# A change to a kernel

A Trainium2 kernel in raw Bass. Each change is traced through the code before it is run; then its result is given, and at the end why.

## The inputs

From the reference program:

~~~python
kernel_name = 'mk_decoder_preln_d2_seqx_r8_6d664f'
~~~

The reference program's inputs, by name, type and shape:

~~~text
x: float32 [2, 512, 128]
ctx_768: float32 [2, 77, 96]
L0_attn_cons_vec: float32 [16]
L0_attn_Wq: float32 [128, 128]
L0_attn_bq: float32 [128]
L0_attn_Wk: float32 [128, 128]
L0_attn_bk: float32 [128]
L0_attn_Wv: float32 [128, 128]
L0_attn_bv: float32 [128]
L0_attn_cg_W: float32 [128, 16]
L0_attn_cg_b: float32 [16]
L0_attn_am_W: float32 [16, 16]
L0_attn_am_b: float32 [16]
L0_attn_ca_Win: float32 [128, 384]
L0_attn_ca_bin: float32 [384]
L0_attn_ca_Wout: float32 [128, 128]
L0_attn_ca_bout: float32 [128]
L0_attn_mc_Win: float32 [128, 384]
L0_attn_mc_bin: float32 [384]
L0_attn_mc_Wout: float32 [128, 128]
L0_attn_mc_bout: float32 [128]
L0_attn_Wo: float32 [128, 128]
L0_attn_bo: float32 [128]
L0_xattn_Wq: float32 [128, 128]
L0_xattn_bq: float32 [128]
L0_xattn_Wk: float32 [96, 128]
L0_xattn_bk: float32 [128]
L0_xattn_Wv: float32 [96, 128]
L0_xattn_bv: float32 [128]
L0_xattn_Wo: float32 [128, 128]
L0_xattn_bo: float32 [128]
L0_ffn_centroids: float32 [8, 128]
L0_ffn_routing_bias: float32 [8]
L0_ffn_Wfc_r: float32 [8, 512, 128]
L0_ffn_Wproj_r: float32 [8, 128, 512]
L0_ffn_Wfc_sh: float32 [2, 512, 128]
L0_ffn_Wproj_sh: float32 [2, 128, 512]
L1_attn_qkv_w: float32 [384, 128]
L1_attn_qkv_b: float32 [384]
L1_attn_proj_w: float32 [128, 128]
L1_attn_proj_b: float32 [128]
L1_xattn_Wq: float32 [128, 128]
L1_xattn_bq: float32 [128]
L1_xattn_Wk: float32 [96, 128]
L1_xattn_bk: float32 [128]
L1_xattn_Wv: float32 [96, 128]
L1_xattn_bv: float32 [128]
L1_xattn_W1: float32 [128, 256]
L1_xattn_b1: float32 [256]
L1_xattn_W2: float32 [256, 128]
L1_xattn_b2: float32 [128]
L1_ffn_Wg: float32 [16, 128]
L1_ffn_W1: float32 [16, 128, 128]
L1_ffn_W2: float32 [16, 64, 128]
L1_ffn_Ws1: float32 [128, 256]
L1_ffn_Ws2: float32 [128, 128]
~~~

## The kernel

This version passes the check below. Parts that the changes do not touch are left out, as marked.

~~~python
from contextlib import ExitStack
import numpy as np
import concourse.bass as bass
from concourse import mybir
F32 = mybir.dt.float32
BF16 = mybir.dt.bfloat16
F32R = mybir.dt.float32r
ALU = mybir.AluOpType
ACT = mybir.ActivationFunctionType
AX = mybir.AxisListType
P = 128
D = 128
NB, S = 2, 512
NT = NB * S // P
TPB = S // P
HALF = 512
CTX_LEN, CTX_D = 77, 96
# ... lines 18 to 21 left out
class Sems:
    def __init__(self, nc, ctx):
        self.nc, self.ctx, self.made = nc, ctx, {}
# ... lines 25 to 28 left out
    def recycle(self, keep=()):
        done = [n for n in self.made if n not in keep]
        self.nc.all_engine_barrier()
        self.nc.clear_and_free_semaphores([self.made.pop(n) for n in done])
        self.nc.all_engine_barrier()
class Chain:
    def __init__(self, eng, sem):
        self.eng, self.sem, self.n = eng, sem, 0
    def __call__(self, ins):
        self.n += 1
        ins.then_inc(self.sem, 1)
        self.eng.wait_ge(self.sem, self.n)
class LayerNorm:
    def __init__(self, K, tag):
        self.K, self.tag = K, tag
        self.stats_done = K.sem(f"{tag}_stats_done")
        self.aggr_done = K.sem(f"{tag}_aggr_done")
        self.var_ready = K.sem(f"{tag}_var_ready")
        self.std_ready = K.sem(f"{tag}_std_ready")
        self.rstd_ready = K.sem(f"{tag}_rstd_ready")
        self.xn_ready = K.sem(f"{tag}_xn_ready")
        self.turned = K.sem(f"{tag}_turned")
        self.h_ready = K.sem(f"{tag}_h_ready")
    def vector(self, dve):
        K, nc = self.K, self.K.nc
        for i in range(NT):
            nc.vector.bn_stats(K.stats[:, i, :], K.x_tok[:, i, :]).then_inc(self.stats_done, 1)
# ... lines 56 to 69 left out
        K, nc = self.K, self.K.nc
# ... lines 71 to 75 left out
        K, nc = self.K, self.K.nc
# ... lines 77 to 80 left out
    def wait(self, eng):
        eng.wait_ge(self.h_ready, 2)
class Job:
    def __init__(self, q, k, v, rows, heads, hd, b, key_tiles, q0, k0, out, scale, width, mparts, after=()):
        self.q, self.k, self.v, self.rows = q, k, v, rows
        self.heads, self.hd, self.b, self.key_tiles, self.q0, self.k0 = heads, hd, b, key_tiles, q0, k0
        self.out, self.scale, self.width, self.mparts = out, scale, width, mparts
        self.after = after
        self.G = len(heads)
        self.keys = sum(n for _, n in key_tiles)
        per = max(1, min(self.G, 512 // self.keys))
        self.a_blocks = [(qt, list(range(j, j + per))) for j in range(0, self.G, per) for qt in range(TPB)]
        self.pairs = [(kt, j) for kt in range(len(key_tiles)) for j in range(0, self.G, 2)]
class Attention:
    A_SLOTS, B_SLOTS, P_SLOTS = 2, 2, 5
    A_BANK, B_BANK, O_BANK, MISC_BANK = 0, 2, 6, 7
    def __init__(self, K, tag, jobs, lead, probs, osb, negmax, prologue=(), extras=None, held=()):
        self.K, self.jobs, self.lead = K, jobs, lead
        self.probs, self.osb, self.negmax = probs, osb, negmax
        self.a_scores_ready = K.sem(f"{tag}_a_scores_ready")
        self.a_max_done = K.sem(f"{tag}_a_max_done")
        self.m_turned = K.sem(f"{tag}_m_turned")
        self.m_first_part = K.sem(f"{tag}_m_first_part")
        self.b_scores_ready = K.sem(f"{tag}_b_scores_ready")
        self.probs_ready = K.sem(f"{tag}_probs_ready")
        self.pv_done = K.sem(f"{tag}_pv_done")
        self.o_evacuated = K.sem(f"{tag}_o_evacuated")
        self.o_turned = K.sem(f"{tag}_o_turned")
        self.sums_inverted = K.sem(f"{tag}_sums_inverted")
        self.misc_read = K.sem(f"{tag}_misc_read")
        self.m_landed = [K.sem(f"{tag}_m_landed{i}") for i in range(lead + 1)]
        self.a_at, self.pair_at, self.pv_at = {}, {}, {}
        self.group_end = []
        a = g = v = 0
        for u, job in enumerate(jobs):
            for i in range(len(job.a_blocks)):
                self.a_at[u, i] = a
                a += 1
            for i, (kt, j) in enumerate(job.pairs):
                self.pair_at[u, i] = g
                g += 1
                if j + 2 >= job.G:
                    self.group_end.append((g - 1, u, kt))
                    self.pv_at[u, kt] = v
                    v += 1
        self.pv_of_pair = [next(n for n, (e, _, _) in enumerate(self.group_end) if e >= i) for i in range(g)]
        self.order = list(prologue)
        self._schedule(extras or {}, held)
        self.free_at, self.count, before = {}, {}, None
        for step in self.order:
            read = self.misc_read_when(step)
            if read:
                self.free_at[step] = (before, read)
                before = read
# ... lines 135 to 139 left out
    def _schedule(self, extras, held):
        order, jobs, lead = self.order, self.jobs, self.lead
# ... lines 142 to 194 left out
        before = self.free_at[step][0]
# ... lines 196 to 207 left out
    def tensor(self, pe):
        K, nc, ps = self.K, self.K.nc, self.K.ps
        for step in self.order:
# ... lines 211 to 239 left out
            elif kind == "B":
                kt, j0 = job.pairs[i]
                g = self.pair_at[u, i]
                if i == 0:
                    pe.wait_ge(self.m_landed[u % (self.lead + 1)], 32 * (u // (self.lead + 1) + 1))
# ... lines 245 to 275 left out
    def vector(self, dve):
        nc, ps = self.K.nc, self.K.ps
        turned = 0
        for step in self.order:
# ... lines 280 to 284 left out
            if kind == "A":
# ... lines 286 to 288 left out
                if i == 0 and u > self.lead:
                    dve.wait_ge(self.m_turned, u - self.lead)
# ... lines 291 to 295 left out
            elif kind == "M":
                slot = u % (self.lead + 1)
                dve.wait_ge(self.m_turned, u + 1)
                if u > self.lead:
                    dve.wait_ge(self.m_landed[slot], 32 * (u // (self.lead + 1)))
                row = ps[0:job.G, self.MISC_BANK, :]
                part = job.mparts[0:job.G, slot, :, :]
                nc.vector.tensor_copy(part[:, 0, :], row).then_inc(self.m_first_part, 1)
                dve.wait_ge(self.m_first_part, u + 1)
                first = part[:, 0, :] if part.dtype == BF16 else as_f32(part[:, 0, :])
                nc.vector.tensor_tensor(part[:, 1, :], row, first, ALU.subtract).then_inc(self.misc_read, 1)
            elif kind == "T":
                dve.wait_ge(self.o_turned, u + 1)
                hd, G, w = job.hd, job.G, job.width
                tile = ps[:, self.MISC_BANK, 0:TPB * G * w].rearrange("p (t j w) -> p t j w", t=TPB, w=w)
                inv = self.K.inv[:, 0:TPB * G].rearrange("p (t j) -> p t j", t=TPB)
                nc.vector.reciprocal(inv, tile[:, :, :, hd]).then_inc(self.sums_inverted, 1)
# ... lines 313 to 343 left out
    def sync(self, sp):
        for step in self.order:
# ... lines 346 to 355 left out
            for part in range(2):
                row = job.rows + part
                dst, src = job.q[row:row + 1, h0:h0 + job.G, job.q0:job.q0 + S], job.mparts[0:job.G, slot, part, :]
                if src.dtype == F32R:
                    dst, src = as_f32(dst), as_f32(src)
                sp.dma_start(dst, src).then_inc(self.m_landed[slot], 16)
class Stacks:
    def __init__(self, K, tag, items, slots, bufs, scratch, bank):
        self.K, self.items, self.slots, self.scratch, self.bank = K, items, slots, scratch, bank
        self.full, self.rest, self.parts = bufs
        self.projected = K.sem(f"{tag}_projected")
        self.gate_done = K.sem(f"{tag}_gate_done")
        self.f_by_act = K.sem(f"{tag}_f_by_act")
        self.f_by_dve = K.sem(f"{tag}_f_by_dve")
        self.part1_done = K.sem(f"{tag}_part1_done")
        self.rest_done = K.sem(f"{tag}_rest_done")
        self.part2_done = K.sem(f"{tag}_part2_done")
        self.part3_done = K.sem(f"{tag}_part3_done")
        self.v_done = K.sem(f"{tag}_v_done")
        self.stored = [K.sem(f"{tag}_stored{i}") for i in range(slots)]
        self.cut = [n for n, it in enumerate(items) if it["kind"] in "qk"]
        self.stacked = [K.sem(f"{tag}_stacked{i}") for i in range(len(self.cut))]
# ... lines 378 to 390 left out
    def stacked_when(self, n):
        it = self.items[n]
        return self.stacked[self._m(n)], 16 * it["parts"]
    def v_when(self, n):
        return self.read_when(n)
# ... lines 396 to 404 left out
    def _slot_free(self, eng, n):
        m = self._m(n)
        if m >= self.slots:
            eng.wait_ge(self.stored[m % self.slots], 16 * (m // self.slots))
    def pe_project(self, pe, n):
        K, nc, it = self.K, self.K.nc, self.items[n]
# ... lines 411 to 416 left out
            last = nc.tensor.matmul(K.ps[:, bank, 0:it["cols"]], it["w"], it["h"][:, it["t0"]:it["t0"] + it["cols"]],
                                    start=True, stop=True)
        last.then_inc(self.projected, 1)
    def act_first(self, act, n):
        K, nc, it = self.K, self.K.nc, self.items[n]
        if it["kind"] == "v":
            return
        cols = it["cols"]
        product = K.ps[:, self.bank(n), 0:cols]
        if it["kind"] == "gate":
# ... lines 427 to 430 left out
            nc.scalar.activation(K.gate[:, 0:cols], product, ACT.Sigmoid, bias=it["bias"]).then_inc(self.gate_done, 1)
# ... lines 432 to 447 left out
    def dve_read(self, dve, n):
        K, nc, it = self.K, self.K.nc, self.items[n]
# ... lines 450 to 458 left out
        elif it.get("gated"):
# ... lines 460 to 462 left out
            cols = it["cols"]
# ... lines 464 to 466 left out
    def gpsimd(self, pool):
        nc = self.K.nc
        for m, n in enumerate(self.cut):
            it = self.items[n]
            slot, cols = m % self.slots, it["cols"]
# ... lines 472 to 487 left out
    def sp_store(self, sp, n):
# ... lines 489 to 491 left out
        m, cols = self._m(n), it["cols"]
# ... lines 493 to 499 left out
        sp.dma_start(self.scratch[m][:, :, 0:cols].rearrange("a p t -> p a t"), parts) \
            .then_inc(self.stored[slot], 16)
    def sp_load(self, sp, n):
# ... lines 503 to 505 left out
        m, cols, np_, hd = self._m(n), it["cols"], it["parts"], it["hd"]
        sp.wait_ge(self.stored[m % self.slots], 16 * (m // self.slots + 1))
        row = 0
        for size in range(np_, 0, -1):
            first = 0 if it["kind"] == "q" else np_ - size
            sp.dma_start(it["stack"][row:row + size * hd, :, it["s0"]:it["s0"] + cols],
                         self.scratch[m][first:first + size, :, 0:cols].rearrange("a (d h) t -> (a d) h t", d=hd)) \
                .then_inc(self.stacked[m], 16)
            row += size * hd
# ... lines 515 to 523 stand in the diff
PASSES = [(HIGH, HIGH), (HIGH, LOW), (LOW, HIGH)]
def as_f32(ap):
    return ap.bitcast(F32)
def three_passes(nc, out, weights, moving, start, stop):
    for i, (a, b) in enumerate(PASSES):
# ... lines 529 to 534 left out
BF16_ONES = float(np.frombuffer(np.array([0x3F803F80], np.uint32).tobytes(), np.float32)[0])
def fill_stack(ops, stack, value):
    flat = stack.rearrange("p h t -> p (h t)").bitcast(F32)
    return ops.memset(flat, BF16_ONES if value else 0.0)
def turn_tiles(nc, pe, K, src, bank0, ready, sem, first=0, count=NT):
    for i in range(first, first + count):
        if ready is not None:
# ... lines 542 to 547 stand in the diff
        K = Kernel()
        K.nc = nc
        K.sem = Sems(nc, ctx)
        def sb(name, shape, dt=F32, where=ctx):
            return where.enter_context(nc.sbuf_tensor(name, shape, dt))
        K.ps = ctx.enter_context(nc.psum_tensor("ps", [P, 8, 512], F32))
        K.x_tok = sb("x_tok", [P, NT, D])
        K.h_ft = sb("h_ft", [P, NB * S])
        K.xn = sb("xn", [P, NT, D])
        K.stats = sb("stats", [P, NT, 6])
        K.mv = sb("mv", [P, NT, 2])
        K.std = sb("std", [P, 3, NT])
        K.ident = sb("ident", [P, P])
        K.inv = sb("inv", [P, 64])
        K.gate = sb("gate", [P, HALF])
# ... lines 563 to 604 stand in the diff
        ws2 = sb("ws2", [P, D])
        xw1 = sb("xw1", [D, 256])
        xw2 = sb("xw2", [P, 2, D])
        keep = ("ffn0_loaded", "rest_loaded", "f1_stored")
# ... lines 609 to 612 left out
        with ExitStack() as st:
            cross_attention_wide(K, sb, st, W, col, row, A, y_ft, tok_a, ft_a,
                                 (wfc, wproj, w1, w2, ws1, ws2, xw1, xw2), ffn0_loaded, rest_loaded)
        K.sem.recycle(keep)
        with ExitStack() as st:
            experts_gelu(K, sb, st, W, routing_b, wfc, wproj, ffn0_loaded, nc)
        K.sem.recycle(keep)
        ffn0.close()
        with ExitStack() as st:
            quantised_attention(K, sb, st, W, col, row, qkv_w, proj_w, tok_a, ft_a, nc)
        K.sem.recycle(keep)
        with ExitStack() as st:
            cross_attention_heads(K, sb, st, W, col, row, y_ft, tok_a, ft_a, xw1, xw2, rest_loaded, nc)
        K.sem.recycle(keep)
        with ExitStack() as st:
            experts_silu(K, sb, st, W, w1, w2, ws1, ws2, out, rest_loaded, nc)
CAUSAL_W = 0.7
# ... lines 630 to 637 stand in the diff
        self.mix_ready = K.sem("mix_ready")
        self.mix_step = K.sem("mix_step")
        self.c_ready = K.sem("c_ready")
        self.bias_added = K.sem("bias_added")
        super().__init__(K, "att0", jobs, lead, *bufs[:3], prologue=prologue, extras=extras, held=held)
        self.mixes = [s for s in self.order if s[0] in "CD"]
        self.mix_at = {s: n + 1 for n, s in enumerate(self.mixes)}
        steps, self.step_at = 0, {}
        for s in self.mixes:
            steps += (s[0], s[2]) in (("C", 1), ("D", 1))
# ... lines 648 to 654 stand in the diff
        return super().misc_read_when(step)
    def read(self, step):
        return self.free_at[step][1]
    def last_turned(self, eng, b, meta):
        u = max(n for n, j in enumerate(self.jobs) if j.b == b and j.meta == meta)
        eng.wait_ge(*self.free_at["T", u, 0][1])
    def extra_tensor(self, pe, step):
# ... lines 662 to 669 stand in the diff
        if kind not in "CD":
            return
        half = slice(b * S, (b + 1) * S)
        self.misc_free(pe, step)
        if i == 0 or (kind, i) == ("C", 2):
            self.last_turned(pe, b, kind == "D")
            src = self.tok_b if i == 0 else self.tok_a
            for t in range(TPB):
                last = nc.tensor.transpose(ps[:, bank, t * P:(t + 1) * P], src[:, b * TPB + t, :], K.ident[:, :])
        elif i == 1:
            pe.wait_ge(*self.read((kind, b, 0)))
            w = self.W["L0_attn_ca_Wout" if kind == "C" else "L0_attn_mc_Wout"]
            last = nc.tensor.matmul(ps[:, bank, :], w[:, :], self.ft_a[:, half], start=True, stop=True)
# ... lines 683 to 690 left out
        kind, b, i = step
# ... lines 692 to 695 left out
        elif kind in "CD" and i == 0:
# ... lines 697 to 701 left out
    def extra_vector(self, dve, step):
        K, nc = self.K, self.K.nc
        kind, b, i = step
        if kind == "P":
            self.stk.dve_read(dve, b)
        if kind not in "CD" or i == 0:
# ... lines 708 to 712 left out
            nc.vector.tensor_scalar(self.c_ft[:, half], product, self.col["L0_attn_ca_bout"], CAUSAL_W, ALU.add,
                                    ALU.mult).then_inc(self.mix_read_dve, 1)
# ... lines 715 to 721 left out
        elif i == 1:
            nc.vector.tensor_scalar(self.ft_a[:, half], product, self.col["L0_attn_mc_bout"], META_W, ALU.add,
                                    ALU.mult).then_inc(self.mix_read_dve, 1)
            dve.wait_ge(*self.read(step))
            nc.vector.scalar_tensor_tensor(out=self.ft_a[:, half], in0=self.c_ft[:, half], scalar=1.0 - META_W,
                                           in1=self.ft_a[:, half], op0=ALU.mult, op1=ALU.add) \
                .then_inc(self.c_ready, 1)
            tiles = K.x_tok[:, b * TPB:(b + 1) * TPB, :]
            nc.vector.tensor_tensor(tiles, tiles, self.row["L0_attn_bo"].unsqueeze(1).broadcast_to([P, TPB, D]),
                                    ALU.add).then_inc(self.bias_added, 1)
        else:
            dve.wait_ge(self.bias_added, b + 1)
            tiles = K.x_tok[:, b * TPB:(b + 1) * TPB, :]
            nc.vector.tensor_tensor(tiles, tiles, product.rearrange("p (t d) -> p t d", d=D),
                                    ALU.add).then_inc(self.mix_read_dve, 1)
    def extra_sync(self, sp, step):
        kind, n, _ = step
        if kind == "Q":
# ... lines 740 to 747 stand in the diff
    k16 = sb("k_gated", [P, 16, T], BF16, st)
    q4 = sb("q_wide", [P, 4, T], F32R, st)
    k4 = sb("k_wide", [P, 4, T], F32R, st)
    v16 = sb("v_gated", [P, NB, TPB, 16, 32], F32, st)
    v4 = sb("v_wide", [P, NB, TPB, 4, 64], F32, st)
    tok_b = sb("tok_b", [P, NT, D], F32, st)
    c_ft = K.xn[:, :, :].rearrange("p t d -> p (t d)")
    gate_bias = sb("gate_bias", [P, 1], F32, st)
    m16 = q16[96:100, 0:3, :].rearrange("p s (a t) -> p s a t", a=2)
    m4 = k16[96:100, 0:6, :].rearrange("p h t -> p (h t)").bitcast(F32R).rearrange("p (s a t) -> p s a t", s=3, a=2)
    items = []
    def q_or_k(kind, w, b, stack, hd, parts, h=None, **more):
        items.append(dict(kind=kind, w=W["L0_attn_" + w][:, :], bias=col["L0_attn_" + w.replace("W", "b")],
                          h=h or K.h_ft, t0=b * S, cols=S, s0=b * S, stack=stack, hd=hd, parts=parts, **more))
    def v_of(w, b, v, hd, h=None, **more):
        items.append(dict(kind="v", w=W["L0_attn_" + w][:, :], bias=row["L0_attn_" + w.replace("W", "b")],
                          h=h or K.h_ft, cols=S, hd=hd, tiles=[(b * S + t * P, P) for t in range(TPB)],
                          dst=lambda t, size: v[0:size, b, t, :, 0:hd], **more))
    wide_q, wide_k = as_f32(q4[:, :, :]), as_f32(k4[:, :, :])
    for b in range(NB):
        items.append(dict(kind="gate", w=W["L0_attn_cg_W"][:, :], bias=gate_bias[:, :], h=K.h_ft, t0=b * S, cols=S))
# ... lines 769 to 780 left out
    scratch = [nc.dram_tensor(f"parts0_{i}", [n, D, S], BF16 if n == 3 else F32).ap() for i, n in enumerate(shapes)]
    PROLOGUE = 4
    stk = Stacks(K, "stk0", items, 2, stack_buffers(sb, "0", 2, st), scratch,
                 lambda n: 2 + n if n < PROLOGUE else Attention.MISC_BANK)
    def jobs_of(kind, b, first):
        out = []
        when = [stk.stacked_when(first), stk.stacked_when(first + 1), stk.v_when(first + 2)]
        for g in range(0, 16, 4) if kind == "gated" else (0, 2):
            if kind == "gated":
                job = Job(q16, k16, v16, 72, list(range(g, g + 4)), 8, b, KEY_TILES, b * S, b * S, tok_a,
                          8.0 ** -0.5, 32, m16, when)
            else:
                job = Job(q4, k4, v4, 96, [g, g + 1], 32, b, KEY_TILES, b * S, b * S, tok_b, 32.0 ** -0.5, 64, m4,
                          when)
            job.meta = kind == "meta"
# ... lines 796 to 806 stand in the diff
            extras.setdefault(at + gap * i + 1, []).append(("Q", first + i, 0))
            extras.setdefault(at + gap * i + 2, []).append(("R", first + i, 0))
    extras = {}
    item_steps(4, 3, 1, extras)
    item_steps(7, 4, 12, extras)
    item_steps(11, 3, 40, extras)
    for i in range(3):
        extras.setdefault(46 + i, []).append(("C", 0, i))
    item_steps(14, 3, 50, extras)
# ... lines 816 to 820 left out
    held = 14
    extras["held", held] = batch1 + [("D", 0, 0), ("D", 0, 1), ("D", 0, 2)]
    extras["end"] = [("D", 1, 0), ("D", 1, 1), ("D", 1, 2)]
    prologue = [("P", n, 0) for n in range(PROLOGUE)]
# ... lines 825 to 858 stand in the diff
        @block.gpsimd
        def _(pool):
            made = Chain(pool, w_ident)
            made(nc.gpsimd.memset(K.ident[:, :], 0.0))
# ... lines 863 to 879 stand in the diff
            pe.wait_ge(gate_sum, 2)
# ... lines 881 to 889 stand in the diff
            summed(nc.vector.tensor_tensor(gate_bias[:, :], gate_bias[:, :], col["L0_attn_cg_b"], ALU.add))
            dve.wait_ge(filled_pool, 6)
            att.vector(dve)
def attention_block(nc, att):
    with nc.Block() as block:
        @block.sync
        def _(sp):
            att.sync(sp)
        @block.scalar
        def _(act):
            att.scalar(act)
        @block.tensor
        def _(pe):
            att.tensor(pe)
        @block.vector
        def _(dve):
            att.vector(dve)
def add_product(nc, dve, K, bank0, bias_row, done, added):
    for b in range(NB):
        tiles = K.x_tok[:, b * TPB:(b + 1) * TPB, :]
# ... lines 910 to 917 left out
def cross_attention_wide(K, sb, st, W, col, row, A, y_ft, tok_a, ft_a, late, ffn0_loaded, rest_loaded):
    nc = K.nc
    wfc, wproj, w1, w2, ws1, ws2, xw1, xw2 = late
    NK = CTX_LEN
# ... lines 922 to 932 left out
    with nc.Block() as block:
# ... lines 934 to 945 left out
            nc.tensor.matmul(K.ps[:, 7, 0:NB * NK], W["L0_xattn_Wk"][:, :], y_ft[:, :], start=True,
                             stop=True).then_inc(n["kv_done"], 1)
# ... lines 948 to 954 left out
                nc.tensor.matmul(K.ps[:, 2 + b, :], W["L0_xattn_Wq"][:, :], K.h_ft[:, b * S:(b + 1) * S],
                                 start=True, stop=True).then_inc(n["q_done"], 1)
# ... lines 957 to 979 left out
        def _(act):
            act.wait_ge(n["kv_done"], 1)
            nc.scalar.activation(kx[:, :], K.ps[:, 7, 0:NB * NK], ACT.Identity,
                                 bias=col["L0_xattn_bk"]).then_inc(n["k_out"], 1)
            ln.scalar(act)
            for b in range(NB):
                act.wait_ge(n["q_done"], b + 1)
                nc.scalar.activation(qx[:, b * S:(b + 1) * S], K.ps[:, 2 + b, :], ACT.Identity,
                                     bias=col["L0_xattn_bq"]).then_inc(n["q_out"], 1)
# ... lines 989 to 995 left out
            for b in range(NB):
                act.wait_ge(n["o_done"], b + 1)
                nc.scalar.copy(ft_a[:, b * S:(b + 1) * S], K.ps[:, 2 + b, :]).then_inc(n["o_out"], 1)
# ... lines 999 to 1024 left out
def top2(nc, dve, K, sb, st, tag, E, keys):
    chain = Chain(dve, K.sem(tag + "_top2"))
# ... lines 1027 to 1045 left out
def experts_gelu(K, sb, st, W, routing_b, wfc, wproj, ffn0_loaded, nc):
# ... lines 1047 to 1081 left out
    def wait_low(eng, m):
        mine = low_by_pool(m)
        eng.wait_ge(n["low_pool" if mine else "low_dve"], sum(low_by_pool(t) == mine for t in range(m + 1)))
    def weighted_tile(m):
        return hid[:, m % SLOTS, :]
    def wait_tile(eng, m):
        if m < SHARED:
            eng.wait_ge(n["gelu_done"], m + 1)
        else:
            eng.wait_ge(n["weighted"], m - SHARED + 1)
# ... lines 1092 to 1098 left out
    def cut_weights_low(eng, ops, k):
        e = order[k]
        if k >= WS:
            eng.wait_ge(n["hid_used"], PER * (k - WS + 1))
        eng.wait_ge(n["w_high"], 2 * (k + 1))
# ... lines 1104 to 1286 left out
def tensor_range(nc, pe_go, pe_done, K, dve, chain, r, bank, row, ident_done=None):
    pass
def quantised_attention(K, sb, st, W, col, row, qkv_w, proj_w, tok_a, ft_a, nc):
    H, hd = 16, 8
    T = NB * S
    ln = LayerNorm(K, "ln3")
    qs = sb("qs_q", [96, H, T], BF16, st)
# ... lines 1294 to 1302 left out
    ones = sb("ones1", [1, P], F32, st)
    sscale = sb("sscale", [P, 1], F32, st)
    before = ExitStack()
# ... lines 1306 to 1329 left out
    def ranged(chain, src, dst):
        chain(nc.vector.tensor_reduce(dst[:, 0:1], src, AX.X, ALU.min))
        return nc.vector.tensor_reduce(dst[:, 1:2], src, AX.X, ALU.max)
    with nc.Block() as block:
        @block.gpsimd
        def _(pool):
            filled = Chain(pool, n["filled"])
# ... lines 1337 to 1343 stand in the diff
            for a in range(4):
                pe.wait_ge(n["w_quant"], a + 1)
                nc.tensor.transpose(K.ps[:, 7, a * P:(a + 1) * P], wq[:, a, :], K.ident[:, :]) \
                    .then_inc(n["w_turned"], 1)
# ... lines 1348 to 1372 left out
        def _(dve):
            chain = Chain(dve, K.sem("q1_chain"))
            for a in range(4):
                src = qkv_w[:, a, :] if a < 3 else proj_w[:, :]
# ... lines 1377 to 1409 left out
            dve.wait_ge(n["filled"], 5)
# ... lines 1411 to 1418 left out
        def _(sp):
            sp.wait_ge(n["filled"], 3)
# ... lines 1421 to 1428 left out
    with ExitStack() as s2:
        mparts = sb("mparts_q", [4, 3, 2, 512], BF16, s2)
        jobs = [Job(qs, ks, v, 72, list(range(g, g + 4)), 8, b, KEY_TILES, b * S, b * S, tok_a, sscale, 32, mparts)
                for b in range(NB) for g in (0, 4, 8, 12)]
        jobs[0].after = [(n["stacked"], 32), (n["v_done"], 2)]
        att = Attention(K, "attq", jobs, 2, *attention_buffers(sb, "q", s2))
        attention_block(nc, att)
    with nc.Block() as block:
        @block.vector
        def _(dve):
            chain = Chain(dve, K.sem("q1_chain2"))
# ... lines 1440 to 1448 left out
        def _(pe):
            spread_pe(pe, 3, 6)
            pe.wait_ge(n["o_quant"], 1)
            turn_tiles(nc, pe, K, tok_a, 0, None, n["o_turned"])
            for i in range(NT):
                if i % TPB == 0:
                    pe.wait_ge(n["o_tok"], i // TPB + 1)
                nc.tensor.matmul(K.ps[:, 2 + i // TPB, P * (i % TPB):P * (i % TPB) + P], ft_a[:, i * P:(i + 1) * P],
                                 wqT[:, 3, :], start=True, stop=True, skip_group_check=True).then_inc(n["y_done"], 1)
        @block.scalar
        def _(act):
            for b in range(NB):
                act.wait_ge(n["o_turned"], TPB * (b + 1))
                nc.scalar.copy(ft_a[:, b * S:(b + 1) * S], K.ps[:, b, :]).then_inc(n["o_tok"], 1)
def cross_attention_heads(K, sb, st, W, col, row, y_ft, tok_a, ft_a, xw1, xw2, rest_loaded, nc):
    H, hd, NK = 16, 8, CTX_LEN
    ln = LayerNorm(K, "ln4")
    qs = sb("qs_x", [96, H, NB * S], BF16, st)
# ... lines 1467 to 1473 stand in the diff
                  tiles=[(b * NK, NK) for b in range(NB)],
                  dst=lambda t, size: v[0:size, t, 0, :, 0:hd])]
    for b in range(NB):
        items.append(dict(kind="q", w=W["L1_xattn_Wq"][:, :], bias=col["L1_xattn_bq"], h=K.h_ft, t0=b * S, cols=S,
                          stack=qs, hd=hd, parts=3, s0=b * S))
    scratch = [nc.dram_tensor(f"partsx_{i}", [3, D, S], BF16).ap() for i in range(3)]
    stk = Stacks(K, "stkx", items, 3, stack_buffers(sb, "x", 3, st), scratch, lambda n: 2 + n)
    every = range(len(items))
    mparts = sb("mparts_x", [4, 5, 2, 512], BF16, st)
# ... lines 1483 to 1501 stand in the diff
            att.sync(sp)
        @block.tensor
        def _(pe):
            for i in range(2):
                stk.pe_project(pe, i)
            ln.tensor(pe)
            ln.wait(pe)
            for i in (2, 3):
                stk.pe_project(pe, i)
            att.tensor(pe)
        @block.scalar
        def _(act):
            stk.act_first(act, 0)
            ln.scalar(act)
            stk.act_second(act, 0)
            for i in (2, 3):
                stk.act_first(act, i)
                stk.act_second(act, i)
            att.scalar(act)
        @block.vector
        def _(dve):
            ln.vector(dve)
            dve.wait_ge(filled, 4)
            stk.dve_read(dve, 1)
            att.vector(dve)
    n = {k: K.sem("x1_" + k) for k in ("o_turned", "o_out", "h_done", "h_out", "y_done", "added")}
    with nc.Block() as block:
        @block.tensor
        def _(pe):
            turn_tiles(nc, pe, K, tok_a, 0, None, n["o_turned"])
            pe.wait_ge(rest_loaded, 16 * 6)
            for b in range(NB):
                pe.wait_ge(n["o_out"], b + 1)
                for f in range(2):
                    nc.tensor.matmul(K.ps[:, 2 + 2 * b + f, :], xw1[:, f * P:(f + 1) * P],
                                     ft_a[:, b * S:(b + 1) * S], start=True, stop=True).then_inc(n["h_done"], 1)
# ... lines 1538 to 1546 left out
        def _(act):
            for b in range(NB):
                act.wait_ge(n["o_turned"], TPB * (b + 1))
                nc.scalar.copy(ft_a[:, b * S:(b + 1) * S], K.ps[:, b, :]).then_inc(n["o_out"], 1)
            for b in range(NB):
                for f in range(2):
                    act.wait_ge(n["h_done"], 2 * b + f + 1)
                    nc.scalar.activation(relu[:, f, b * S:(b + 1) * S], K.ps[:, 2 + 2 * b + f, :], ACT.Relu,
                                         bias=col[("L1_xattn_b1a", "L1_xattn_b1b")[f]]).then_inc(n["h_out"], 1)
# ... lines 1556 to 1690 left out
def _layout(np, I):
    A = {"x": I["x"], "ctx_768": np.transpose(I["ctx_768"], (2, 0, 1)).reshape(CTX_D, NB * CTX_LEN)}
    def column(a):
        return a.reshape(-1, 1)
    def row(a):
# ... lines 1696 to 1728 left out
    pr = np.concatenate([I["L0_ffn_Wproj_r"], I["L0_ffn_Wproj_sh"]])
    A["L0_ffn_Wproj"] = np.transpose(pr.reshape(10, D, 4, P), (3, 0, 2, 1)).reshape(P, 40, D)
    qkv_w, qkv_b = I["L1_attn_qkv_w"], I["L1_attn_qkv_b"]
    A["L1_attn_qkv_w"] = np.concatenate([by_dim(qkv_w[:D].T, 16).T, by_dim(qkv_w[D:2 * D].T, 16).T, qkv_w[2 * D:]])
    A["L1_attn_proj_w"] = I["L1_attn_proj_w"]
    for i, x in enumerate("qkv"):
        b = qkv_b[i * D:(i + 1) * D]
        A[f"L1_attn_b{x}"] = column(b if x == "v" else by_dim(b, 16))
    A["L1_attn_proj_b"] = row(I["L1_attn_proj_b"])
    A["L1_xattn_W1"] = I["L1_xattn_W1"]
    A["L1_xattn_b1a"], A["L1_xattn_b1b"] = column(I["L1_xattn_b1"][:P]), column(I["L1_xattn_b1"][P:])
    A["L1_xattn_W2"] = np.transpose(I["L1_xattn_W2"].reshape(2, P, D), (1, 0, 2))
    A["L1_xattn_b2"] = row(I["L1_xattn_b2"])
    A["L1_ffn_Wg"] = I["L1_ffn_Wg"].T
    w1 = I["L1_ffn_W1"].reshape(8, 2, D, 2, 64)
# ... lines 1744 to 1749 stand in the diff
    import concourse.bacc as _bacc
    from concourse import mybir as _mybir
    from concourse.bass_utils import run_bass_kernel_spmd as _run
    nc = _bacc.Bacc("TRN2", target_bir_lowering=False, num_devices=1)
    laid = _layout(_np, {k: _np.asarray(a) for k, a in inputs.items()})
    arrays, args = {}, {}
    for name, a in laid.items():
        arrays[f"in_{name}_dram"] = a
        args[name] = nc.dram_tensor(f"in_{name}_dram", a.shape, _mybir.dt.from_np(a.dtype),
# ... lines 1759 to 1763 left out
~~~

## The check

Each version is built for the chip and then run in the instruction-level simulator with its race detector on. The run must end, and the outputs must be finite and agree with the reference within bounds. A version can fail by a data race, a semaphore race, a deadlock, NaN or inf, wrong values, a read of memory that it has not written, or a refusal by the build. The simulator fills memory that was never written with NaN and refuses most reads of bytes that still belong to an earlier tile.

## Change 1, to the kernel above

~~~diff
--- before.py
+++ after.py
@@ -515,9 +515,9 @@
 def stack_buffers(sb, tag, slots, where):
     return (sb("full_" + tag, [P, slots, HALF], F32, where), sb("rest_" + tag, [P, slots, HALF], F32, where),
             sb("parts_" + tag, [P, slots, 2 * HALF], F32R, where))
-def clear_v(nc, eng, chain, v, hd):
-    chain(nc.gpsimd.memset(v[:, :, :, :, :].rearrange("p b t h w -> p (b t h w)"), 0.0))
-    chain(nc.gpsimd.memset(v[:, :, :, :, hd:hd + 1].rearrange("p b t h w -> p (b t h) w"), 1.0))
+def clear_v(ops, chain, v, hd):
+    chain(ops.memset(v[:, :, :, :, :].rearrange("p b t h w -> p (b t h w)"), 0.0))
+    chain(ops.memset(v[:, :, :, :, hd:hd + 1].rearrange("p b t h w -> p (b t h) w"), 1.0))
 class Kernel:
     pass
 HIGH, LOW = 0, 1
@@ -542,6 +542,16 @@
             pe.wait_ge(ready, i + 1)
         nc.tensor.transpose(K.ps[:, bank0 + i // TPB, P * (i % TPB):P * (i % TPB) + P], src[:, i, :],
                             K.ident[:, :]).then_inc(sem, 1)
+SQUARES = ["L0_attn_Wq", "L0_attn_Wk", "L0_attn_Wv", "L0_attn_cg_W", "L0_attn_ca_Wq", "L0_attn_ca_Wk",
+           "L0_attn_ca_Wv", "L0_attn_mc_Wq", "L0_attn_mc_Wk", "L0_attn_mc_Wv", "L0_attn_ca_Wout", "L0_attn_mc_Wout",
+           "L0_attn_Wo", "L0_xattn_Wq", "L0_xattn_Wo", "L1_xattn_Wq"]
+FIRST_SQUARES = 4
+CONTEXT_WEIGHTS = ["L0_xattn_Wk", "L0_xattn_Wv", "L1_xattn_Wk", "L1_xattn_Wv"]
+COLUMNS = ["L0_attn_bq", "L0_attn_bk", "L0_attn_ca_bq", "L0_attn_ca_bk", "L0_attn_mc_bq", "L0_attn_mc_bk",
+           "L0_attn_ca_bout", "L0_attn_mc_bout", "L0_attn_cg_b", "L0_attn_am_b", "L0_xattn_bq", "L0_xattn_bk",
+           "L1_xattn_bq", "L1_xattn_bk", "L1_attn_bq", "L1_attn_bk", "L1_attn_bv", "L1_xattn_b1a", "L1_xattn_b1b"]
+ROWS = ["L0_attn_bv", "L0_attn_ca_bv", "L0_attn_mc_bv", "L0_attn_bo", "L0_xattn_bv", "L0_xattn_bo",
+        "L1_attn_proj_b", "L1_xattn_bv", "L1_xattn_b2"]
 def decoder_kernel(nc, A, out):
     ctx = ExitStack()
     with ctx:
@@ -563,42 +573,36 @@
         y_ft = sb("y_ft", [CTX_D, NB * CTX_LEN])
         tok_a = sb("tok_a", [P, NT, D])
         ft_a = sb("ft_a", [P, NB * S])
-        W = {}
-        def weight(name, rows, cols):
-            W[name] = sb("w_" + name, [rows, cols])
-            return W[name]
-        squares = ["L0_attn_Wq", "L0_attn_Wk", "L0_attn_Wv", "L0_attn_ca_Wq", "L0_attn_ca_Wk", "L0_attn_ca_Wv",
-                   "L0_attn_mc_Wq", "L0_attn_mc_Wk", "L0_attn_mc_Wv", "L0_attn_ca_Wout", "L0_attn_mc_Wout",
-                   "L0_attn_Wo", "L0_attn_cg_W", "L0_xattn_Wq", "L0_xattn_Wo", "L1_xattn_Wq"]
-        for n in squares:
-            weight(n, D, D)
-        for n in ("L0_xattn_Wk", "L0_xattn_Wv", "L1_xattn_Wk", "L1_xattn_Wv"):
-            weight(n, CTX_D, D)
-        weight("L0_attn_am_W", 16, D)
-        weight("L0_attn_cons_vec", 16, 1)
-        columns = ["L0_attn_bq", "L0_attn_bk", "L0_attn_ca_bq", "L0_attn_ca_bk", "L0_attn_mc_bq", "L0_attn_mc_bk",
-                   "L0_attn_ca_bout", "L0_attn_mc_bout", "L0_attn_cg_b", "L0_attn_am_b", "L0_xattn_bq",
-                   "L0_xattn_bk", "L1_xattn_bq", "L1_xattn_bk", "L1_attn_bq", "L1_attn_bk", "L1_attn_bv",
-                   "L1_xattn_b1a", "L1_xattn_b1b"]
-        cols_sb = sb("bias_columns", [P, len(columns)])
-        col = {n: cols_sb[:, i:i + 1] for i, n in enumerate(columns)}
-        rows = ["L0_attn_bv", "L0_attn_ca_bv", "L0_attn_mc_bv", "L0_attn_bo", "L0_xattn_bv", "L0_xattn_bo",
-                "L1_attn_proj_b", "L1_xattn_bv", "L1_xattn_b2"]
-        rows_sb = sb("bias_rows", [P, len(rows), D])
-        row = {n: rows_sb[:, i, :] for i, n in enumerate(rows)}
-        weight("L0_ffn_centroids", D, 8)
+        W, col, row = {}, {}, {}
+        squares_sb = sb("square_weights", [P, len(SQUARES), D])
+        context_sb = sb("context_weights", [CTX_D, len(CONTEXT_WEIGHTS), D])
+        columns_sb = sb("bias_columns", [P, len(COLUMNS)])
+        rows_sb = sb("bias_rows", [P, len(ROWS), D])
+        modulation = sb("modulation", [16, D + 1])
+        for i, n in enumerate(SQUARES):
+            W[n] = squares_sb[:, i, :]
+        for i, n in enumerate(CONTEXT_WEIGHTS):
+            W[n] = context_sb[:, i, :]
+        for i, n in enumerate(COLUMNS):
+            col[n] = columns_sb[:, i:i + 1]
+        for i, n in enumerate(ROWS):
+            row[n] = rows_sb[:, i, :]
+        W["L0_attn_am_W"], W["L0_attn_cons_vec"] = modulation[:, 0:D], modulation[:, D:D + 1]
+        W["L0_ffn_centroids"] = sb("centroids", [D, 8])
+        W["L1_ffn_Wg"] = sb("w_gate", [D, 16])
         routing_b = sb("routing_b", [P, 8])
-        weight("L1_ffn_Wg", D, 16)
         qkv_w = sb("qkv_w", [P, 3, D])
         proj_w = sb("proj_w", [P, D])
         w_ident = K.sem("w_ident")
         K.sem("f1_stored")
         x_loaded, w_loaded, ffn0_loaded, rest_loaded = (K.sem(n) for n in (
             "x_loaded", "w_loaded", "ffn0_loaded", "rest_loaded"))
-        n_w = len(squares) + 6 + len(columns) + len(rows) + 5
         with ExitStack() as st:
-            gated_attention(K, sb, st, A, W, col, row, columns, rows, routing_b, qkv_w, proj_w, y_ft, tok_a, ft_a,
-                            squares, w_ident, x_loaded, w_loaded)
+            packed = [(squares_sb, "squares"), (columns_sb, "columns"), (rows_sb, "rows"), (modulation, "modulation"),
+                      (context_sb, "context_weights"), (y_ft, "ctx_768"), (routing_b, "L0_ffn_routing_bias"),
+                      (W["L0_ffn_centroids"], "L0_ffn_centroids"), (W["L1_ffn_Wg"], "L1_ffn_Wg"),
+                      (qkv_w, "L1_attn_qkv_w"), (proj_w, "L1_attn_proj_w")]
+            gated_attention(K, sb, st, A, W, col, row, packed, tok_a, ft_a, w_ident, x_loaded, w_loaded)
         w1 = sb("w1", [D, 16, 128])
         w2 = sb("w2", [P, 8, D])
         ws1 = sb("ws1", [D, 256])
@@ -630,8 +634,8 @@
 META_W = (0.9 - 0.8) / 0.2 * 0.3
 KEY_TILES = [(t * P, P) for t in range(TPB)]
 class GatedAttention(Attention):
-    def __init__(self, K, stk, in_misc, bufs, jobs, lead, prologue, extras, held, W, col, row):
-        self.stk, self.in_misc, self.W, self.col, self.row = stk, in_misc, W, col, row
+    def __init__(self, K, stk, stk_prologue, bufs, jobs, lead, prologue, extras, held, W, col, row):
+        self.stk, self.stk_prologue, self.W, self.col, self.row = stk, stk_prologue, W, col, row
         self.tok_a, self.tok_b, self.ft_a, self.c_ft = bufs[3:]
         self.mix_read_act = K.sem("mix_read_act")
         self.mix_read_dve = K.sem("mix_read_dve")
@@ -648,7 +652,7 @@
             self.step_at[s] = steps
     def misc_read_when(self, step):
         kind, u, i = step
-        if kind == "P" and self.in_misc(u):
+        if kind == "P" and u >= self.stk_prologue:
             return self.stk.read_when(u)
         if kind in "CD":
             return self.counted(self.mix_read_act if i == 0 else self.mix_read_dve)
@@ -662,8 +666,10 @@
         K, nc, ps, bank = self.K, self.K.nc, self.K.ps, self.MISC_BANK
         kind, b, i = step
         if kind == "P":
-            if self.in_misc(b):
+            if b >= self.stk_prologue:
                 self.misc_free(pe, step)
+            if b == self.stk_prologue:
+                pe.wait_ge(*self.late_loaded)
             if self.stk.items[b].get("meta") is not None:
                 pe.wait_ge(self.c_ready, self.stk.items[b]["meta"] + 1)
             self.stk.pe_project(pe, b)
@@ -740,8 +746,7 @@
             self.stk.sp_store(sp, n)
         elif kind == "R":
             self.stk.sp_load(sp, n)
-def gated_attention(K, sb, st, A, W, col, row, columns, rows, routing_b, qkv_w, proj_w, y_ft, tok_a, ft_a, squares,
-                    w_ident, x_loaded, w_loaded):
+def gated_attention(K, sb, st, A, W, col, row, packed, tok_a, ft_a, w_ident, x_loaded, w_loaded):
     nc = K.nc
     T = NB * S
     q16 = sb("q_gated", [P, 16, T], BF16, st)
@@ -796,11 +801,16 @@
             when = []
             out.append(job)
         return out
+    padded = K.sem("padded")
+    zero_words, one_words = ft_a[0:24, 0:T // 2], ft_a[0:26, T // 2:T]
+    zeros, ones = zero_words.bitcast(BF16), one_words.bitcast(BF16)
+    wide_ones = tok_b[0:2, :, :].rearrange("p t d -> p (t d)")
     jobs = []
     for b in range(NB):
         jobs += jobs_of("gated", b, 7 * b + 1) + jobs_of("causal", b, 7 * b + 4)
     for b in range(NB):
         jobs += jobs_of("meta", b, 14 + 3 * b)
+    jobs[0].after = jobs[0].after + [(padded, 48)]
     def item_steps(first, n, at, extras, gap=2):
         for i in range(n):
             extras.setdefault(at + gap * i, []).append(("P", first + i, 0))
@@ -825,34 +835,37 @@
     for n in range(PROLOGUE):
         prologue += [("Q", n, 0), ("R", n, 0)]
     bufs = (*attention_buffers(sb, "0", st), tok_a, tok_b, ft_a, c_ft)
-    att = GatedAttention(K, stk, lambda n: n >= PROLOGUE, bufs, jobs, 2, prologue, extras, (held,), W, col, row)
+    att = GatedAttention(K, stk, PROLOGUE, bufs, jobs, 2, prologue, extras, (held,), W, col, row)
     ln = LayerNorm(K, "ln0")
     filled_dve, filled_pool = K.sem("filled_dve"), K.sem("filled_pool")
     gate_ready, gate_sum = K.sem("gate_ready"), K.sem("gate_sum")
-    n_loads = len(squares) + 6 + len(columns) + len(rows) + 6
+    late_loaded = K.sem("late_loaded")
+    att.late_loaded = (late_loaded, 16 * (len(packed) - 3))
+    squares = packed[0][0]
+    x_tiles = A["x"].rearrange("b (t p) d -> p (b t) d", p=P)
+    def whole(tile):
+        return tile[:, :] if len(tile.shape) == 2 else tile[:, :, :]
     with nc.Block() as block:
         @block.sync
         def _(sp):
-            sp.dma_start(K.x_tok[:, :, :], A["x"].rearrange("b (t p) d -> p (b t) d", p=P)).then_inc(x_loaded, 16)
-            for n in squares + ["L0_xattn_Wk", "L0_xattn_Wv", "L1_xattn_Wk", "L1_xattn_Wv", "L0_attn_am_W",
-                                "L0_attn_cons_vec"]:
-                sp.dma_start(W[n][:, :], A[n]).then_inc(w_loaded, 16)
-            sp.wait_ge(filled_dve, 1)
-            sp.wait_ge(filled_pool, 2)
+            sp.dma_start(K.x_tok[:, 0:TPB, :], x_tiles[:, 0:TPB, :]).then_inc(x_loaded, 16)
+            sp.dma_start(squares[:, 0:FIRST_SQUARES, :], A["squares"][:, 0:FIRST_SQUARES, :]).then_inc(w_loaded, 16)
+            for tile, name in packed[1:4]:
+                src = A[name] if tile.shape[0] == A[name].shape[0] else A[name].broadcast_to(list(tile.shape))
+                sp.dma_start(whole(tile), src).then_inc(w_loaded, 16)
+            sp.dma_start(squares[:, FIRST_SQUARES:, :], A["squares"][:, FIRST_SQUARES:, :]).then_inc(late_loaded, 16)
+            for tile, name in packed[4:]:
+                src = A[name] if tile.shape[0] == A[name].shape[0] else A[name].broadcast_to(list(tile.shape))
+                sp.dma_start(whole(tile), src).then_inc(late_loaded, 16)
             att.sync(sp)
         @block.scalar
         def _(act):
-            for n in columns:
-                act.dma_start(col[n], A[n]).then_inc(w_loaded, 16)
-            for n in rows:
-                act.dma_start(row[n], A[n].broadcast_to([P, D])).then_inc(w_loaded, 16)
-            act.dma_start(routing_b[:, :], A["L0_ffn_routing_bias"].broadcast_to([P, 8])).then_inc(w_loaded, 16)
-            act.dma_start(W["L0_ffn_centroids"][:, :], A["L0_ffn_centroids"]).then_inc(w_loaded, 16)
-            act.dma_start(W["L1_ffn_Wg"][:, :], A["L1_ffn_Wg"]).then_inc(w_loaded, 16)
-            act.dma_start(qkv_w[:, :, :], A["L1_attn_qkv_w"].rearrange("(a p) d -> p a d", p=P)) \
-                .then_inc(w_loaded, 16)
-            act.dma_start(proj_w[:, :], A["L1_attn_proj_w"]).then_inc(w_loaded, 16)
-            act.dma_start(y_ft[:, :], A["ctx_768"]).then_inc(w_loaded, 16)
+            act.dma_start(K.x_tok[:, TPB:NT, :], x_tiles[:, TPB:NT, :]).then_inc(x_loaded, 16)
+            act.wait_ge(filled_pool, 3)
+            act.dma_start(q16[48:72, :, :], zeros.unsqueeze(1).broadcast_to([24, 16, T])).then_inc(padded, 16)
+            act.dma_start(k16[48:74, :, :], ones.unsqueeze(1).broadcast_to([26, 16, T])).then_inc(padded, 16)
+            act.dma_start(wide_k[96:98, :, :], wide_ones.unsqueeze(1).broadcast_to([2, 4, T])) \
+                .then_inc(padded, 16)
             ln.scalar(act)
             act.wait_ge(gate_sum, 2)
             att.scalar(act)
@@ -863,17 +876,17 @@
             made(nc.gpsimd.affine_select(out=K.ident[:, :], in_=K.ident[:, :], compare_op=ALU.not_equal, fill=1.0,
                                          base=0, pattern=[[-1, P]], channel_multiplier=1))
             filled = Chain(pool, filled_pool)
-            filled(fill_stack(nc.gpsimd, q16[0:96, :, :], 0))
-            filled(nc.gpsimd.memset(wide_k[96:128, :, :], 1.0))
-            clear_v(nc, pool, filled, v16, 8)
-            clear_v(nc, pool, filled, v4, 32)
+            filled(nc.gpsimd.memset(zero_words, 0.0))
+            filled(nc.gpsimd.memset(one_words, BF16_ONES))
+            filled(nc.gpsimd.memset(wide_ones, 1.0))
+            clear_v(nc.gpsimd, filled, v4, 32)
             nc.gpsimd.memset(K.inv[:, :], 1.0).then_inc(filled_pool, 1)
             stk.gpsimd(pool)
         @block.tensor
         def _(pe):
             pe.wait_ge(w_ident, 2)
             ln.tensor(pe)
-            pe.wait_ge(w_loaded, 16 * n_loads)
+            pe.wait_ge(w_loaded, 16 * 4)
             nc.tensor.matmul(K.ps[:, 7, 0:1], W["L0_attn_am_W"][:, :], W["L0_attn_cons_vec"][:, :],
                              start=True, stop=True).then_inc(gate_ready, 1)
             ln.wait(pe)
@@ -881,9 +894,10 @@
             att.tensor(pe)
         @block.vector
         def _(dve):
-            fill_stack(nc.vector, k16[0:96, :, :], 1).then_inc(filled_dve, 1)
-            dve.wait_ge(x_loaded, 16)
+            dve.wait_ge(x_loaded, 32)
             ln.vector(dve)
+            filled = Chain(dve, filled_dve)
+            clear_v(nc.vector, filled, v16, 8)
             dve.wait_ge(gate_ready, 1)
             summed = Chain(dve, gate_sum)
             summed(nc.vector.tensor_tensor(gate_bias[:, :], K.ps[:, 7, 0:1], col["L0_attn_am_b"], ALU.add))
@@ -1337,7 +1351,7 @@
             filled(nc.gpsimd.memset(ones[:, :], 1.0))
             filled(fill_stack(nc.gpsimd, qs[:, :, :], 0))
             filled(fill_stack(nc.gpsimd, ks[:, :, :], 1))
-            clear_v(nc, pool, filled, v, hd)
+            clear_v(nc.gpsimd, filled, v, hd)
         @block.tensor
         def _(pe):
             pe.wait_ge(n["filled"], 1)
@@ -1467,7 +1481,8 @@
     ks = sb("ks_x", [96, H, NB * NK], BF16, st)
     v = sb("v_x", [P, NB, 1, H, 32], F32, st)
     relu = sb("relu_x", [P, 2, NB * S], F32, st)
-    filled = K.sem("x1_filled")
+    filled, padded = K.sem("x1_filled"), K.sem("x1_padded")
+    zeros = sb("zeros_x", [24, NB * S], BF16, st)
     items = [dict(kind="k", w=W["L1_xattn_Wk"][:, :], bias=col["L1_xattn_bk"], h=y_ft, t0=0, cols=NB * NK, stack=ks,
                   hd=hd, parts=3, s0=0),
              dict(kind="v", w=W["L1_xattn_Wv"][:, :], bias=row["L1_xattn_bv"], h=y_ft, cols=NB * D, hd=hd,
@@ -1483,19 +1498,20 @@
     jobs = [Job(qs, ks, v, 72, list(range(g, g + 4)), 8, b, [(0, NK)], b * S, b * NK, tok_a, 8.0 ** -0.5, 32, mparts)
             for b in range(NB) for g in (0, 4, 8, 12)]
     for b in range(NB):
-        jobs[4 * b].after = [stk.stacked_when(0), stk.stacked_when(2 + b), stk.v_when(1)]
+        jobs[4 * b].after = [(padded, 16), stk.stacked_when(0), stk.stacked_when(2 + b), stk.v_when(1)]
     att = Attention(K, "attx", jobs, 4, *attention_buffers(sb, "x", st))
     with nc.Block() as block:
         @block.gpsimd
         def _(pool):
             fill = Chain(pool, filled)
+            fill(nc.gpsimd.memset(zeros[:, :], 0.0))
             fill(fill_stack(nc.gpsimd, ks[:, :, :], 1))
-            fill(fill_stack(nc.gpsimd, qs[:, :, :], 0))
-            clear_v(nc, pool, fill, v, hd)
+            clear_v(nc.gpsimd, fill, v, hd)
             stk.gpsimd(pool)
         @block.sync
         def _(sp):
             sp.wait_ge(filled, 2)
+            sp.dma_start(qs[48:72, :, :], zeros[:, :].unsqueeze(1).broadcast_to([24, H, NB * S])).then_inc(padded, 16)
             for i in every:
                 stk.sp_store(sp, i)
                 stk.sp_load(sp, i)
@@ -1744,6 +1760,12 @@
     A["L1_ffn_W1"] = np.transpose(w1, (2, 0, 3, 1, 4)).reshape(D, 16, 128)
     A["L1_ffn_W2"] = np.transpose(I["L1_ffn_W2"].reshape(8, P, D), (1, 0, 2))
     A["L1_ffn_Ws1"], A["L1_ffn_Ws2"] = I["L1_ffn_Ws1"], I["L1_ffn_Ws2"]
+    A["squares"] = np.stack([A.pop(n) for n in SQUARES], axis=1)
+    A["context_weights"] = np.stack([A.pop(n) for n in CONTEXT_WEIGHTS], axis=1)
+    A["columns"] = np.concatenate([A.pop(n) for n in COLUMNS], axis=1)
+    A["rows"] = np.stack([A.pop(n) for n in ROWS], axis=1)
+    A["modulation"] = np.concatenate([A.pop("L0_attn_am_W"), A.pop("L0_attn_cons_vec")], axis=1)
+    A["L1_attn_qkv_w"] = np.transpose(A["L1_attn_qkv_w"].reshape(3, P, D), (1, 0, 2))
     return {k: np.ascontiguousarray(a) for k, a in A.items()}
 def kernel(**inputs):
     import numpy as _np
~~~

### Trace

**Step 1. The hunks in order.**
- `clear_v` takes `ops` instead of `nc, eng`; both memsets go through `ops`.
- Module lists `SQUARES`, `CONTEXT_WEIGHTS`, `COLUMNS`, `ROWS`, and `FIRST_SQUARES = 4`, appear.
- Separate weight tiles become views of `squares_sb`, `context_sb`, `modulation`; `packed` lists 11 tiles.
- `in_misc` becomes `stk_prologue`; PE waits `late_loaded` at `b == self.stk_prologue`.
- `padded`, `zero_words`, `one_words` (in `ft_a`) and `wide_ones` (in `tok_b`) appear; job 0 gains `(padded, 48)`.
- SP and ACT load lists are rewritten; three padding DMAs write `q16[48:72]`, `k16[48:74]`, `wide_k[96:98]`.
- Pool fills the sources and `v4`; DVE clears `v16`; `w_loaded` waits 64, `x_loaded` 32.
- The heads block gets `zeros_x` and a padding DMA into `qs[48:72]`.
- `_layout` packs the arrays.

**Step 2. Do the packed views hold the right data?** `A["squares"]` is a stack at axis 1 of sixteen [128,128] arrays, giving [128,16,128], as `squares_sb`. Columns concatenate to [128,19]. `rows` stacks [1,128] arrays to [1,9,128]; shape[0] 1 against 128 selects the broadcast. Modulation is [16,128] with [16,1], so [16,129]. Context is [96,4,128]. `qkv` goes [384,128] to (3,128,128) to [128,3,128], the same mapping as the old rearrange. The lists contain the same names as before, with only `cg_W` moved, and both layout and kernel use one list, so indices agree. The three-dimensional handles take `tile[:, :, :]`, the others `[:, :]`.

**Step 3. Load counts.** `w_loaded`: first squares plus `packed[1:4]` (columns, rows, modulation) is 4 loads, 64, matching `16 * 4`. `late_loaded`: remaining squares plus `packed[4:]`, 7 tiles, is 8 loads, 128, matching `16 * (11 - 3)`. `x_loaded`: one load from SP and one from ACT, 32. Each wait asks for the complete total, so early partial increments from engines of another DMA cannot satisfy it; the Trainium skill's DMA page says only the full count means landed data.

**Step 4. Does anything read a late weight early?** Prologue items 0 to 3 are gate, q, k, v for batch 0: `cg_W`, `Wq`, `Wk`, `Wv`, exactly the first four entries. Item 4 is the first with `ca_Wq`; `item_steps(4, 3, 1, extras)` places it, and PE waits 128 just before its projection. C at 46 uses `ca_Wout` and later work uses `Wo`, after that wait on the PE queue. Column and row tiles are in the early group: ACT reaches them behind `gate_sum`, DVE behind `gate_ready`, both downstream of PE's `w_loaded` wait. `y_ft`, `routing_b` and `qkv_w` are read in later blocks, and PE has waited for all of 128 in this one.

**Step 5. Padding sources.** `ft_a[0:24, 0:512]` fp32 bitcast gives [24,1024] bf16, equal to T. `ft_a[0:26, 512:1024]` gives [26,1024]. `tok_b[0:2]` flattens 8*128 to 1024 fp32. Broadcast targets are [24,16,1024], [26,16,1024], [2,4,1024], with matching dtypes, so no cast on the ACT queue. Pool's first three chained increments are precisely these memsets, and ACT waits `filled_pool, 3`. All three DMAs total 48 and job 0 waits 48.

**Step 6. Are the sources overwritten during the DMA?** `ft_a` is next written at mix steps from 46 on; `tok_b` by causal jobs. Both writes follow PE work issued after job 0. If `after` is waited by PE before job 0's first product, the chain DMA to PE to evacuating engine closes it. The lines that consume `after` are left out; the lists elsewhere, of (semaphore, value) pairs, show the form, and the new pair has that form.

**Step 7. Do the padding DMAs collide with other writers?** `sp_load` writes sizes 3, 2, 1 times 8 rows: 24+16+8 = 48, rows 0 to 47 of `q16` and `k16`. Wide stacks with two parts write 64+32 = 96 rows, 0 to 95. m rows are 72 and 73 for gated q, 96 and 97 for wide q. `m16` and `m4` live on partitions 96:100. The pads are 48:72, 48:74 and 96:98: disjoint from all. The removed SP waits on `filled_dve` and `filled_pool` protected overlapping fills, which are gone.

**Step 8. Is a row read that nobody now writes?** Old fills covered q rows 0:96. Now q rows 72:74 are unwritten until m lands, and 74:96 never. Would an A product reading 72 or 73 see NaN? The tensor lines for A and B are left out. The wide case informs: `q4[96:98]` was never filled in the passing code, so its A products stop at `rows` = 96, and `q4[98:]` was never written, so B stops at 98 there. Gated jobs pass `rows` = 72 through the same `Job` class; the analogous extents are 72 and 74, exactly covered by stack rows 0:48, pad 48:72, m 72:74, and `k16` up to 74. A fixed 96 in A would be consistent with the wide case too, so this remains the weakest point, though the field `rows` argues against it.

**Step 9. DVE and Pool fills.** Pool increments: 3 source fills, 2 for `v4`, 1 for `K.inv`, total 6. DVE's `filled_pool, 6` is therefore complete and now covers `K.inv` too. `v16` memsets run on DVE with a chain wait after each, so the ones column follows the zeros, and `dve_read` for item 3 follows on the same engine behind those waits. PE reads V only after `v_when`. The view [128, 4096] fp32 in SBUF is legal for a VectorE memset.

**Step 10. Could a cycle form?** ACT waits only for three Pool fills before `ln.scalar`; Pool waits on nobody for them. DVE needs x, whose halves are issued first on both queues. PE's late wait depends on loads issued on SP before `att.sync`. No cycle results.

**Step 11. Heads block.** Fills: zeros 1, `ks` 2, `v` 3 and 4. SP's `filled, 2` covers `zeros` and `ks`; DVE's 4 covers `v`. The pad DMA writes qs rows 48:72, stack loads 0:48. Jobs 0 and 4 wait `(padded, 16)`. `zeros_x` is never overwritten in that block. It costs 2 KiB per partition where this block holds, apart from the attention buffers, about 100 KiB with the late weights, against about 140 KiB, counted the same way, for the corresponding gated-attention tiles, so space is not at issue.

**Step 12. Construction order.** `stk_prologue` is set before `super().__init__`, which calls `misc_read_when`. `att.late_loaded` is set before the block traces. `jobs[0].after` is extended before `GatedAttention` is built. `late_loaded`, `padded` and `x_loaded` reach totals that are waited for, so the later clear has no increment outstanding.

**Step 13. Weighing.** No printed line gives a fault. The riskiest new access is the score product over rows of `q16`/`qs` that lost their full zero fill; the padding DMAs with `(padded, 48)` and `(padded, 16)`, plus the extents implied by `rows`, close it. The residual risk is an unwritten row read in the omitted tensor code. The forecast is a pass.

Verdict before the run: it passes the check (chance of passing: 84 in 100).

### Result

The version passed the check.

## Why change 1 passed

A near version read memory that it had not written, or went out of bounds:

~~~text
RuntimeError: Attempt to read data for sbuf tensor q_gated (id: 28) accessed memory that's partially uninitialized
~~~

From that version to this one (the hunks that bear on the fault; 6 others are left out):

~~~diff
--- before.py
+++ after.py
@@ -802,4 +802,8 @@
             out.append(job)
         return out
+    padded = K.sem("padded")
+    zero_words, one_words = ft_a[0:24, 0:T // 2], ft_a[0:26, T // 2:T]
+    zeros, ones = zero_words.bitcast(BF16), one_words.bitcast(BF16)
+    wide_ones = tok_b[0:2, :, :].rearrange("p t d -> p (t d)")
     jobs = []
     for b in range(NB):
@@ -807,4 +811,5 @@
     for b in range(NB):
         jobs += jobs_of("meta", b, 14 + 3 * b)
+    jobs[0].after = jobs[0].after + [(padded, 48)]
     def item_steps(first, n, at, extras, gap=2):
         for i in range(n):
@@ -853,9 +858,13 @@
                 src = A[name] if tile.shape[0] == A[name].shape[0] else A[name].broadcast_to(list(tile.shape))
                 sp.dma_start(whole(tile), src).then_inc(late_loaded, 16)
-            sp.wait_ge(filled_pool, 2)
             att.sync(sp)
         @block.scalar
         def _(act):
             act.dma_start(K.x_tok[:, TPB:NT, :], x_tiles[:, TPB:NT, :]).then_inc(x_loaded, 16)
+            act.wait_ge(filled_pool, 3)
+            act.dma_start(q16[48:72, :, :], zeros.unsqueeze(1).broadcast_to([24, 16, T])).then_inc(padded, 16)
+            act.dma_start(k16[48:74, :, :], ones.unsqueeze(1).broadcast_to([26, 16, T])).then_inc(padded, 16)
+            act.dma_start(wide_k[96:98, :, :], wide_ones.unsqueeze(1).broadcast_to([2, 4, T])) \
+                .then_inc(padded, 16)
             ln.scalar(act)
             act.wait_ge(gate_sum, 2)
@@ -868,6 +877,7 @@
                                          base=0, pattern=[[-1, P]], channel_multiplier=1))
             filled = Chain(pool, filled_pool)
-            filled(fill_stack(nc.gpsimd, k16[64:96, :, :], 1))
-            filled(nc.gpsimd.memset(wide_k[96:128, :, :], 1.0))
+            filled(nc.gpsimd.memset(zero_words, 0.0))
+            filled(nc.gpsimd.memset(one_words, BF16_ONES))
+            filled(nc.gpsimd.memset(wide_ones, 1.0))
             clear_v(nc.gpsimd, filled, v4, 32)
             nc.gpsimd.memset(K.inv[:, :], 1.0).then_inc(filled_pool, 1)
~~~

The riskiest place is `q16`, which lost its whole fill `fill_stack(nc.gpsimd, q16[0:96, :, :], 0)`. The gated stack loads write 24 + 16 + 8 = 48 rows, 0 to 47, and `sp.dma_start(dst, src)` puts the two maximum parts at 72 and 73. Rows 48 to 71 therefore need another writer before the score products.

That writer is `act.dma_start(q16[48:72, :, :], zeros.unsqueeze(1).broadcast_to([24, 16, T]))`. Its source is ordered by `act.wait_ge(filled_pool, 3)`, and its landing by `(padded, 48)`, the full count of three DMAs. The DMA page gives the rule that only the full increment means landed data.

The near version had no `padded` DMAs. Its pool fills shown were `k16[64:96]` and `wide_k[96:128]`, so no printed line wrote `q16[48:72]`. Its message names `q_gated` as "partially uninitialized", which is the name of `q16`. The reading instruction is not named; likely it is a gated score product over rows up to 72. The rule that fails the run, no read of unwritten bytes, comes from the message and the check. `qs[48:72]` in the heads block got the same padding; its failure without it is not run.

On a chip. No chip run of this version is shown, and a pass in the simulator leaves that open.

The trace in hindsight. The forecast was right. Steps 5, 7 and 8 decided it: 48 stack rows, pad 48:72, maximum parts at 72 and 73, and three increments of 16 against `(padded, 48)`. Recounted: 4 early loads give 64, 8 late loads give 128, Pool increments reach 6, and gated tiles with stack buffers make 140 KiB. Step 8 rested on left-out tensor lines and inferred the extents from `rows`; step 6 rested on the left-out lines that consume `after`. The pass settles that no read touches `q16[74:96]`, which nothing writes, and that the simulator saw no race on the `ft_a` and `tok_b` sources.

To carry over. When a full fill of a stacked operand is replaced by padding of a few rows, tile the read extent exactly: stack rows, pad rows and late rows, each with a writer and a full-count wait before the first product that reads them.
